# A change to a kernel

A Trainium2 kernel in raw Bass. Each change is traced through the code before it is run; then its result is given, and at the end why.

## The inputs

From the reference program:

~~~python
kernel_name = 'mk_xattn_ffn_d1_seqx_r2_3bbf11'
~~~

The reference program's inputs, by name, type and shape:

~~~text
x: float32 [8, 512, 512]
ctx_1024: float32 [8, 512, 512]
mask_BxS2_bf1: bool [8, 512]
L0_xattn_Wq: float32 [512, 512]
L0_xattn_bq: float32 [512]
L0_xattn_Wk: float32 [512, 512]
L0_xattn_bk: float32 [512]
L0_xattn_Wv: float32 [512, 512]
L0_xattn_bv: float32 [512]
L0_xattn_Wo: float32 [512, 512]
L0_xattn_bo: float32 [512]
L0_ffn_Ws: float32 [512, 8]
L0_ffn_bs: float32 [8]
L0_ffn_W1: float32 [8, 512, 2048]
L0_ffn_b1: float32 [8, 2048]
L0_ffn_W2: float32 [8, 2048, 512]
L0_ffn_b2: float32 [8, 512]
~~~

## The kernel

This version passes the check below. Parts that the changes do not touch are left out, as marked.

~~~python
from contextlib import ExitStack
import concourse.bass as bass
from concourse import mybir
F32 = mybir.dt.float32
F32R = mybir.dt.float32r
BF16 = mybir.dt.bfloat16
F16 = mybir.dt.float16
I32 = mybir.dt.int32
U8 = mybir.dt.uint8
ALU = mybir.AluOpType
ACT = mybir.ActivationFunctionType
AX = mybir.AxisListType
P = 128
QUAD = 32
BANK = 512
MASKED = 2.0 ** 100
class Sem:
    def __init__(self, ctx, nc, name):
        self.sem = ctx.enter_context(nc.semaphore(name))
        self.count = 0
class Queues:
    def __init__(self):
        self.steps = {"pe": [], "act": [], "dve": [], "pool": [], "sp": []}
    def put(self, engine, waits, run, done=None, by=1):
        if done is not None:
            done.count += by
        self.steps[engine].append((list(waits), run, done, by))
        return None if done is None else (done, done.count)
    def emit(self, engine, handle):
        reached = {}
        for waits, run, done, by in self.steps[engine]:
            for sem, value in waits:
# ... lines 33 to 36 left out
            if done is not None:
                last.then_inc(done.sem, by)
def attention_moe_kernel(nc, x, ctx_in, mask, Wq, bq, Wk, bk, Wv, bv, Wo, bo,
                         Ws, bs, W1, b1, W2, b2, out, hn_rows, mask_rows):
    B, S, D = x.shape
    SK = ctx_in.shape[1]
    E = Ws.shape[1]
    F = W1.shape[2]
    DH = QUAD
    H = D // DH
    N = B * S
    K = N // E
    DC = D // P
    TB = S // P
    KT = SK // P
    NT = N // P
    HG = P // DH
    GB = H // HG
# ... lines 55 to 63 left out
    put = q.put
    with ExitStack() as top:
        def sem(name):
            return Sem(top, nc, name)
        def sb(scope, name, shape, dt=F32):
            return scope.enter_context(nc.sbuf_tensor(name, shape, dt))
        NGEN = 6
        ps_att = top.enter_context(nc.psum_tensor("ps_att", [P, BANK], F32))
        ps_den = top.enter_context(nc.psum_tensor("ps_den", [P, BANK], F32))
        ps_gen = [top.enter_context(nc.psum_tensor(f"ps_gen{i}", [P, BANK], F32)) for i in range(NGEN)]
        ident = sb(top, "ident", [P, P])
        probs = sb(top, "probs", [P, NT, E])
# ... lines 76 to 90 left out
        def take_bank():
            i = next(k for k in gen_order if k not in gen_open)
            gen_order.remove(i)
            gen_order.append(i)
            if i in gen_late:
                flush()
            waits, gen_free[i] = gen_free[i], []
            return i, waits
        s_gen = sem("s_gen")
        s_ev_act = sem("s_ev_act")
        s_ev_dve = sem("s_ev_dve")
        def raw(ap):
            return ap.bitcast(F32)
# ... lines 104 to 113 left out
        t_x1_all, t_hn_all = [], []
        with ExitStack() as p1:
# ... lines 116 to 124 left out
            xT = [sb(p1, f"xT_{k}", [P, DC, S], F32R) for k in ("hi", "lo")]
            cT = [sb(p1, f"cT_{k}", [P, DC, SK], F32R) for k in ("hi", "lo")]
# ... lines 127 to 132 left out
            NP_ = 6
            p_ring = [sb(p1, f"p_ring{i}", [P, S]) for i in range(NP_)]
            NX = 4
            x_in = [sb(p1, f"x_in{i}", [P, D]) for i in range(NX)]
            maxes = sb(p1, "maxes", [P, HG * TB])
            nmax = [sb(p1, f"nmax_{k}", [HG * TB, P], F32R) for k in ("hi", "lo")]
            rden = sb(p1, "rden", [P, S])
            att_n = sb(p1, "att_n", [P, S])
            oT = [sb(p1, f"oT_{k}", [P, GB, S], F32R) for k in ("hi", "lo")]
# ... lines 142 to 173 left out
            def store_split(bank, dst, view, bias, t_full, waits, stored, lo_waits=()):
                if bias is None:
                    t_hi = put("act", [t_full] + waits, lambda e: e.activation(dst[0], view, ACT.Copy), s_ev_act)
                else:
                    t_hi = put("act", [t_full, t_bias] + waits, lambda e: e.activation(
                        dst[0], view, ACT.Identity, bias=bias), s_ev_act)
                def lo():
                    w = [t_full, t_hi, *lo_waits] + waits
# ... lines 182 to 194 left out
            def load_tile(kind, b, t):
                engine, sems = ("sp", s_first_in) if b == 0 else ("pool", s_x_in)
# ... lines 197 to 199 left out
                tk = put(engine, x_in_free[slot], lambda e: e.dma_start(x_in[slot][:, :], src), sems[slot], 16)
# ... lines 201 to 205 left out
            def transpose_tile(kind, b, t):
# ... lines 207 to 209 left out
                def run(e):
                    for c in range(DC):
                        last = e.transpose(ps_gen[bank][:, c * P:(c + 1) * P], x_in[slot][:, c * P:(c + 1) * P], ident[:, :])
                    return last
                tf = put("pe", free + [tk, t_ident], run, s_gen)
                x_in_free[slot] = [tf]
                view = ps_gen[bank][:, :].rearrange("p (c t) -> p c t", c=DC)
# ... lines 217 to 236 left out
            def load_weight(w, src):
                def chunk(c):
                    slot = staged[0] % NP_
                    staged[0] += 1
                    t_in = put("sp", stage_free[slot], lambda e: e.dma_start(
# ... lines 242 to 246 left out
            def load_wo(c):
                slot = x_turn[0] % NX
                x_turn[0] += 1
                t_in = put("pool", x_in_free[slot], lambda e: e.dma_start(
# ... lines 251 to 283 left out
            bank, free = take_bank()
# ... lines 285 to 288 left out
            bank, free = take_bank()
# ... lines 290 to 302 left out
            def project_v(b, t):
                bank, free = take_bank()
# ... lines 305 to 319 left out
            def project_qk(w, g):
# ... lines 321 to 330 left out
                def finish(tf):
                    bank = held["bank"]
                    gen_open.discard(bank)
                    gen_order.remove(bank)
                    gen_order.append(bank)
                    (t_xT_read if w == "q" else t_cT_read)[:] = [tf]
                    n = ("q", "k").index(w) * DC + c4
                    store_split(bank, [qk[w, "hi"][:, :], qk[w, "lo"][:, :]], ps_gen[bank][:, :],
                                bias_cols[:, n:n + 1], tf, qk_free[w, "hi"], stack, qk_free[w, "lo"])
                def stack(*parts):
                    order = ("hi", "lo", "hi") if w == "q" else ("hi", "hi", "lo")
                    sems = {"hi": s_stack[k][w], "lo": s_stack_lo[k][w]}
                    for part in ("hi", "lo"):
                        for h in range(HG):
                            for r in range(3):
                                if order[r] != part:
                                    continue
                                put("pool" if w == "k" else "sp", [parts[("hi", "lo").index(part)], t_const] + stack_free[k],
                                    lambda e, h=h, r=r, part=part: e.dma_start(
                                        raw(dst[r * DH:(r + 1) * DH, h, :]), raw(qk[w, part][h * DH:(h + 1) * DH, :])), sems[part], 16)
                    t_hi_out, t_lo_out = [(sm, sm.count) for sm in sems.values()]
# ... lines 352 to 360 left out
                def part(i):
                    free = begin() if i == 0 else []
                    wh, wl = w_hi[w][:, i, cols], w_lo[w][:, i, cols]
                    mh, ml = src[0][:, i, :], src[1][:, i, :]
                    psum = ps_gen[held["bank"]][:, :]
                    def run(e):
                        e.matmul(psum, lhsT=wh, rhs=mh, start=(i == 0), stop=False)
                        e.matmul(psum, lhsT=wh, rhs=ml, start=False, stop=False)
                        return e.matmul(psum, lhsT=wl, rhs=mh, start=False, stop=(i == DC - 1))
                    tiles = t_tr["x" if w == "q" else "c", b]
                    assert len(tiles) == 2 * TB
                    waits = free + tiles + t_w[w] if i == 0 else []
                    tf = put("pe", waits, run, s_gen)
# ... lines 374 to 381 left out
            def row_max(g, h, t):
                bank, free = take_bank()
# ... lines 384 to 391 left out
            def max_rows(g):
                tf, tm = last_max[0]
                bank, free = take_bank()
                tt = put("pe", free + [tm, t_ident], lambda e: e.transpose(
                    ps_gen[bank][0:HG * TB, 0:P], maxes[:, :], ident[:, :]), s_gen)
                maxes_free[:] = [tt]
                view = ps_gen[bank][0:HG * TB, 0:P]
                t_hi = put("act", [tt] + nmax_free, lambda e: e.activation(nmax[0][:, :], view, ACT.Copy, scale=-1.0), s_ev_act)
                def lo():
# ... lines 401 to 417 left out
            def scores(g, kt, h):
                ks, qs = kst[g % NST], qst[g % NST]
                slot = sc_turn[0] % NP_
                bank, free = take_bank()
# ... lines 422 to 439 left out
            def attend(g, kt, psum):
                b, c4 = divmod(g, GB)
                slots = [p_slot[g, kt, h] for h in range(HG)]
                def run(e):
                    for h in range(HG):
                        w = v_sb[:, kt, (c4 * HG + h) * DH:(c4 * HG + h + 1) * DH] if psum is ps_att else ones[:, :]
                        last = e.matmul(psum[h * DH:(h + 1) * DH, :], lhsT=w, rhs=p_ring[slots[h][0]][:, :],
                                        start=(kt == 0), stop=(kt == KT - 1))
                    return last
# ... lines 449 to 467 left out
                def split_output():
                    tn = tr[0]
                    bias = bias_cols[:, 2 * DC + c4:2 * DC + c4 + 1]
                    free = list(oT_free)
                    th = put("act", [tn, t_bias] + free, lambda e: e.activation(
                        oT[0][:, c4, :], att_n[:, :], ACT.Identity, bias=bias), s_oh)
                    def lo():
                        tl = put("dve", [tn, th] + free, lambda e: e.scalar_tensor_tensor(
# ... lines 476 to 494 left out
            def output_sum(b, t, chunks):
# ... lines 496 to 498 left out
                bank, free = held_out[b, t]
                cols = slice(t * P, (t + 1) * P)
                def run(e):
                    for c in chunks:
                        oh, ol = oT[0][:, c, cols], oT[1][:, c, cols]
                        wh, wl = w_hi["o"][:, c, :], w_lo["o"][:, c, :]
                        e.matmul(ps_gen[bank][:, :], lhsT=oh, rhs=wh, start=(c == 0), stop=False)
                        e.matmul(ps_gen[bank][:, :], lhsT=oh, rhs=wl, start=False, stop=False)
                        last = e.matmul(ps_gen[bank][:, :], lhsT=ol, rhs=wh, start=False, stop=(c == GB - 1))
                    return last
                return put("pe", free + t_oT[b, chunks[-1]] + t_w["o"], run, s_gen)
            def output_tile(b, t, chunks=tuple(range(GB))):
# ... lines 511 to 515 left out
                bank, _ = held_out[b, t]
# ... lines 517 to 531 left out
            def route_tile(b, t):
                n = b * TB + t
                slot, th, tsh = t_hn[n]
                bank, free = take_bank()
                def run(e):
                    for c in range(DC):
                        last = e.transpose(ps_gen[bank][:, c * P:(c + 1) * P], x_in[slot][:, c * P:(c + 1) * P], ident[:, :])
                    return last
# ... lines 540 to 546 left out
            def logits_tile(b, t):
                n = b * TB + t
                bank, free = take_bank()
                own = hnT_of(n)
                def run(e):
                    for c in range(DC):
                        last = e.matmul(ps_gen[bank][c * QUAD:(c + 1) * QUAD, 0:P], lhsT=ws_sb[:, c, :], rhs=own[:, c, :],
                                        start=True, stop=True)
                    return last
                tf = put("pe", free + [held_hnT[n], t_bias_in, t_ws0], run, s_gen)
                lgT = own[:, 0, :]
                held_lg[n] = put("act", [tf], lambda e: e.activation(
                    lgT, ps_gen[bank][:, 0:P], ACT.Copy), s_ev_act)
                gen_free[bank] = [held_lg[n]]
            def logits_back(b, t):
                n = b * TB + t
                bank, free = take_bank()
                tf = put("pe", free + [held_lg[n]], lambda e: e.transpose(ps_gen[bank][:, 0:P], hnT_of(n)[:, 0, :], ident[:, :]), s_gen)
                hnT_free[:] = [tf]
                parts = ps_gen[bank][:, 0:P].rearrange("p (c w) -> p w c", w=QUAD)[:, 0:E, :]
                ts = put("dve", [tf], lambda e: e.reduce_sum(probs[:, n, :], parts, AX.X), s_ev_dve)
                gen_free[bank] = [ts]
                tl = put("dve", [ts], lambda e: e.tensor_tensor(probs[:, n, :], probs[:, n, :], bs_b[:, :], ALU.add), s_lg)
                if t == TB - 1:
                    softmax_rows(b, tl)
            def softmax_rows(b, t):
                v = probs[:, b * TB:(b + 1) * TB, :]
                def wide(a):
                    return a[:, :].rearrange("p (t a) -> p t a", a=1).to_broadcast([P, TB, E])
                t = put("dve", [t], lambda e: e.reduce_max(rt_max[:, :], v, AX.X), s_lg)
                t = put("dve", [t], lambda e: e.tensor_tensor(v, v, wide(rt_max), ALU.subtract), s_lg)
                t = put("act", [t], lambda e: e.activation(v, v, ACT.Exp), s_hnT)
                t = put("dve", [t], lambda e: e.reduce_sum(rt_sum[:, :], v, AX.X), s_lg)
                t = put("dve", [t], lambda e: e.reciprocal(rt_sum[:, :], rt_sum[:, :]), s_lg)
                t = put("dve", [t], lambda e: e.tensor_tensor(v, v, wide(rt_sum), ALU.mult), s_lg)
                rows = hn_rows[b * S:(b + 1) * S, D:D + E].rearrange("(t p) e -> p t e", p=P)
                put("sp", [t], lambda e: e.dma_start(rows, v), s_probs_store, 16)
# ... lines 584 to 586 left out
            def place(a, b, steps):
                for k, step in enumerate(steps):
                    places.append((a + (b - a) * (k + 0.5) / len(steps), step))
# ... lines 590 to 607 left out
            for b in range(B - 1):
                at = (b + 1) * GB + 0.5
                for step, shift in ((load_residual, -0.24), (add_bias, -0.12), (output_tile, 0.0), (route_tile, 0.15),
                                    (logits_tile, 0.21), (logits_back, 0.27)):
                    place(at + shift, at + shift + 0.52, each(step, b))
            place(0.0, 0.3, [lambda c=c: load_wo(c) for c in range(DC)])
            place(0.4, 0.85, [lambda c=c: wo_steps[c]() for c in range(DC)])
            places.sort(key=lambda p: p[0])
            for step in project_qk("k", 0) + project_qk("q", 0) + project_qk("k", 1) + project_qk("q", 1) :
                step()
# ... lines 618 to 625 left out
            def fill(time):
# ... lines 627 to 629 left out
                while places and places[0][0] < time:
                    places.pop(0)[1]()
            for i in range(NG):
                for kt in range(KT):
# ... lines 634 to 637 left out
                    fill(time[0])
                    if before[0] >= 0:
                        attend(*before, ps_att)
                    fill(time[1])
                    if before[0] >= 0:
                        attend(*before, ps_den)
                    scores(i, kt, 2)
                    fill(time[2])
                    scores(i, kt, 3)
                    fill(time[3])
                    fill(time[4])
# ... lines 649 to 652 left out
            for t in range(TB):
                add_bias(B - 1, t)
            attend(NG - 1, KT - 1, ps_att)
            attend(NG - 1, KT - 1, ps_den)
            for t in range(TB):
                output_sum(B - 1, t, tuple(range(GB - 1)))
            while soon:
                soon.pop(0)()
            flush()
            for t in range(TB):
                output_tile(B - 1, t, (GB - 1,))
                if t > 0:
                    route_tile(B - 1, t - 1)
                flush()
            route_tile(B - 1, TB - 1)
            for f in (logits_tile, logits_back):
                for t in range(TB):
                    f(B - 1, t)
            t_probs = (s_lg, s_lg.count)
            t_x1_all = [(s_x1_store, s_x1_store.count)]
# ... lines 673 to 842 stand in the diff
            t_in, t_sp = {}, {}
            def load_piece(n):
                ex, j = pieces[n]
                r = n % NR
                w1v = W1[ex, :, j * FB:(j + 1) * FB].rearrange("(c p) f -> p c f", p=P)
                w2v = W2[ex, j * FB:(j + 1) * FB, :].rearrange("(c p) d -> p c d", p=P)
# ... lines 849 to 871 stand in the diff
            def transpose_rows(ex, tt):
                slot = (ex % 2) * TT + tt
                k = tt % 2
                psum = ps_tr[k]
                def run(e):
                    for c in range(DC):
                        last = e.transpose(psum[:, c * P:(c + 1) * P], rows[slot][:, c * P:(c + 1) * P], ident[:, :])
                    return last
                tf = put("pe", tr_free[k] + [t_rows[ex, tt]] + t_part2, run, s_gen)
                view = psum[:, :].rearrange("p (c t) -> p c t", c=DC)
                dst = [d[:, :, tt * P:(tt + 1) * P] for d in hT[ex % 2]]
                th = put("act", [tf] + hT_free[ex % 2], lambda e: e.activation(dst[0], view, ACT.Copy), s_ev_act)
                tl = put("dve", [tf, th] + hT_free[ex % 2], lambda e: e.tensor_tensor(dst[1], view, raw(dst[0]), ALU.subtract), s_ev_dve)
                tr_free[k] = [th, tl]
                t_hT[ex] = [th, tl]
            s_gfree = [[], []]
            t_gel = {}
            def up(ex, j):
                n = ex * NPIECE + j // 2
                w = w1s[n % NS]
                col = slice((j % 2) * P, (j % 2 + 1) * P)
                k = j % 2
                hh = hT[ex % 2]
                tf = put("pe", up_free[k] + [t_sp[n][0]] + t_hT[ex], lambda e: three(
                    ps_up[k][:, :], [((w[0][:, c, col], w[1][:, c, col]), (hh[0][:, c, :], hh[1][:, c, :])) for c in range(DC)], e), s_up)
                if j % 2:
                    split_free[n % NS][0] = [tf]
                if j == NF - 1:
                    hT_free[ex % 2] = [tf]
                bias = b1_cols[:, ex * NF + j:ex * NF + j + 1]
                tg = put("act", [tf, t_b1] + s_gfree[k], lambda e: e.activation(
                    gel[k][:, :], ps_up[k][:, :], ACT.Gelu_apprx_tanh, bias=bias), s_gelu)
                th = put("act", [tf, t_b1] + s_gfree[k], lambda e: e.activation(
                    gel_s[k][0][:, :], ps_up[k][:, :], ACT.Gelu_apprx_tanh, bias=bias), s_gelu)
                up_free[k] = [th]
                tl = put("dve", [th], lambda e: e.tensor_tensor(
                    gel_s[k][1][:, :], gel[k][:, :], raw(gel_s[k][0][:, :]), ALU.subtract), s_gel_lo)
                t_gel[ex, j] = [th, tl]
            def down(ex, j):
# ... lines 911 to 918 stand in the diff
                        e.matmul(ps_y[tt], lhsT=gh, rhs=wh, start=(j == 0), stop=False)
# ... lines 920 to 931 stand in the diff
            t_b2 = {}
            def load_b2(ex):
                k = ex % 2
                t_b2[ex] = put("sp", b2_free[k] + t_part2 + t_part1, lambda e: e.dma_start(
                    b2_b[k][:, :], b2[ex:ex + 1, :].to_broadcast([P, D])), s_b2[k], 16)
            t_added = [list(t_x1_all)]
            def finish(ex, tf):
                k = ex % 2
                before = t_added[0]
# ... lines 941 to 947 stand in the diff
                        y_out[tt][:, :], y_sb[tt][:, :], ACT.Copy, scale=rows[slot][:, D + ex:D + ex + 1]), s_y)
                    y_sb_free[tt] = [to]
                    rows_free[slot] = [to]
                    ta = put("pool", [to] + before, lambda e, tt=tt: e.indirect_dma_start(
                        out_tok, bass.IndirectOffsetOnAxis(ap=idx[:, ex, tt:tt + 1], axis=0),
                        y_out[tt][:, :], None, compute_op=ALU.add), s_add[tt], 16)
                    y_out_free[tt] = [ta]
# ... lines 955 to 970 stand in the diff
            up(0, 0)
            for i, (ex, j) in enumerate(order):
# ... lines 973 to 978 stand in the diff
                        load_piece(n + NR)
                    if n + 2 < len(pieces):
# ... lines 981 to 991 stand in the diff
            def _(e):
                q.emit("sp", e)
            @block.gpsimd
            def _(e):
                q.emit("pool", e)
            @block.scalar
            def _(e):
                q.emit("act", e)
            @block.vector
            def _(e):
                q.emit("dve", e)
            @block.tensor
            def _(e):
                q.emit("pe", e)
_INS = ['x', 'ctx_1024', 'mask_BxS2_bf1', 'L0_xattn_Wq', 'L0_xattn_bq', 'L0_xattn_Wk', 'L0_xattn_bk', 'L0_xattn_Wv',
        'L0_xattn_bv', 'L0_xattn_Wo', 'L0_xattn_bo', 'L0_ffn_Ws', 'L0_ffn_bs', 'L0_ffn_W1', 'L0_ffn_b1', 'L0_ffn_W2',
        'L0_ffn_b2']
def kernel(**inputs):
    import numpy as np
    import concourse.bacc as bacc
# ... lines 1012 to 1014 left out
    for name in _INS:
        a = np.ascontiguousarray(inputs[name])
        arrays[f"in_{name}"] = a
        args.append(nc.dram_tensor(f"in_{name}", a.shape, mybir.dt.from_np(a.dtype), kind="ExternalInput").ap())
# ... lines 1019 to 1026 left out
~~~

## The check

Each version is built for the chip and then run in the instruction-level simulator with its race detector on. The run must end, and the outputs must be finite and agree with the reference within bounds. A version can fail by a data race, a semaphore race, a deadlock, NaN or inf, wrong values, a read of memory that it has not written, or a refusal by the build. The simulator fills memory that was never written with NaN and refuses most reads of bytes that still belong to an earlier tile.

## Change 1, to the kernel above

~~~diff
--- before.py
+++ after.py
@@ -673,170 +673,23 @@
             t_hn_all = [(s, s.count) for s in (s_hn_store, s_probs_store)]
             t_part1 = [(s, s.count) for s in (s_gen, s_st, s_av, s_ev_act, s_ev_dve, s_exp, s_oh, s_ol, s_nrm, s_rd,
                                               s_norm, s_hnT, s_lg, s_x1)] + t_x1_all + t_hn_all
-        gate_stack = top
-        idx = sb(gate_stack, "idx", [P, E, K // P], I32)
-        HALF = E // 2
-        A_N, B_N = QUAD, K // QUAD
-        with ExitStack() as p2:
-            s_go = sem("s_go")
-            pT = sb(p2, "pT", [P, 2 * P])
-            expert_of = sb(p2, "expert_of", [P, E])
-            same = sb(p2, "same", [P, P], BF16)
-            tri = sb(p2, "tri", [P, P], BF16)
-            ones_h = sb(p2, "ones_h", [P, P], BF16)
-            ones_f = sb(p2, "ones_f", [P, P])
-            junk = sb(p2, "junk", [P, 2 * P], BF16)
-            cnt = sb(p2, "cnt", [P, 1], F32)
-            cnt_h = sb(p2, "cnt_h", [P, 1], BF16)
-            thr = sb(p2, "thr", [P, 1], I32)
-            cand = sb(p2, "cand", [P, 1], I32)
-            okc = sb(p2, "okc", [P, 1])
-            thr_d = sb(p2, "thr_d", [P, E])
-            thr_b = sb(p2, "thr_b", [P, E])
-            marks = sb(p2, "marks", [P, 2, NT, E], BF16)
-            tot = [sb(p2, f"tot{i}", [P, 2, NT, E]) for i in range(2)]
-            first = sb(p2, "first", [P, 2, NT, E])
-            slot_f = sb(p2, "slot_f", [P, NT, E])
-            slot_e = sb(p2, "slot_e", [P, NT, E])
-            slot_i = sb(p2, "slot_i", [P, NT, E], I32)
-            sa = sb(p2, "sa", [P, NT, E], I32)
-            sbb = sb(p2, "sbb", [P, NT, E], I32)
-            sa_h = sb(p2, "sa_h", [P, NT, E], F16)
-            sb_h = sb(p2, "sb_h", [P, NT, E], F16)
-            iota = sb(p2, "iota", [P, QUAD], F16)
-            tok = sb(p2, "tok", [P, NT], F16)
-            hot_a = sb(p2, "hot_a", [P, NT * E, A_N], F16)
-            hot_b = sb(p2, "hot_b", [P, NT * E, B_N], F16)
-            s_c2, s_sel, s_cnt, s_tot2 = sem("s_c2"), sem("s_sel"), sem("s_cnt"), sem("s_tot2")
-            def dve(waits, run):
-                return put("dve", waits, run, s_sel)
-            TOK0 = N // 2
-            put("pool", t_part1, lambda e: e.iota(iota[:, :], pattern=[[1, QUAD]], base=0, channel_multiplier=0,
-                                                  allow_small_or_imprecise_dtypes=True), s_c2)
-            put("pool", [(s_c2, s_c2.count)], lambda e: e.iota(tok[:, :], pattern=[[P, NT]], base=-TOK0, channel_multiplier=1,
-                                             allow_small_or_imprecise_dtypes=True), s_c2)
-            put("pool", [(s_c2, s_c2.count)], lambda e: e.memset(ones_h[:, :], 1.0), s_c2)
-            put("pool", [(s_c2, s_c2.count)], lambda e: e.memset(ones_f[:, :], 1.0), s_c2)
-            t = (s_c2, s_c2.count)
-            put("pool", [t], lambda e: e.affine_select(out=tri[:, :], in_=ones_h[:, :], compare_op=ALU.is_ge, fill=0.0,
-                                                       base=0, pattern=[[1, P]], channel_multiplier=-1), s_c2)
-            t_c2 = (s_c2, s_c2.count)
-            t = dve(t_part1, lambda e: e.reduce_max(expert_of[:, :], ident[:, :].rearrange("p (t e) -> p e t", e=E), AX.X))
-            t_same = dve([t], lambda e: e.tensor_copy(
-                same[:, :].rearrange("p (t e) -> p t e", e=E),
-                expert_of[:, :].rearrange("p (a e) -> p a e", a=1).to_broadcast([P, P // E, E])))
-            t_thr0 = dve([], lambda e: e.memset(thr[:, :], 0))
-            bank, free = take_bank()
-            def run(e):
-                for r in range(2):
-                    last = e.transpose(ps_gen[bank][:, r * P:(r + 1) * P],
-                                       probs[:, r * 16:(r + 1) * 16, :].rearrange("p t e -> p (t e)"), ident[:, :])
-                return last
-            t = put("pe", free + t_part1, run, s_gen)
-            t_pT = dve([t], lambda e: e.tensor_copy(pT[:, :], ps_gen[bank][:, 0:2 * P]))
-            t_thr = t_thr0
-            for bit in range(29, -1, -1):
-                t = dve([t_thr], lambda e, bit=bit: e.tensor_single_scalar(cand[:, :], thr[:, :], 1 << bit, ALU.bitwise_or))
-                t = dve([t, t_pT], lambda e: e.tensor_scalar(
-                    junk[:, :], pT[:, :], cand[:, 0:1].bitcast(F32), 0.0, ALU.is_ge, ALU.add, accum_out=cnt[:, :]))
-                t = dve([t], lambda e: e.tensor_copy(cnt_h[:, :], cnt[:, :]))
-                t = put("pe", [t, t_same], lambda e: e.matmul(ps_den[:, 0:1], lhsT=same[:, :], rhs=cnt_h[:, :], start=True, stop=True), s_cnt)
-                t = dve([t], lambda e: e.scalar_tensor_tensor(
-                    okc[:, :], ps_den[:, 0:1], float(K), cand[:, :].bitcast(F32), ALU.is_ge, ALU.mult))
-                t_thr = dve([t], lambda e: e.tensor_tensor(thr[:, :].bitcast(F32), thr[:, :].bitcast(F32), okc[:, :], ALU.max))
-            t = dve([t_thr], lambda e: e.tensor_scalar(thr_d[:, :], ident[:, 0:E], thr[:, 0:1].bitcast(F32), None, ALU.mult))
-            t = put("pe", [t, t_c2], lambda e: e.matmul(ps_den[:, 0:E], lhsT=ones_f[:, :], rhs=thr_d[:, :], start=True, stop=True), s_cnt)
-            t = dve([t], lambda e: e.tensor_copy(thr_b[:, :], ps_den[:, 0:E]))
-            wide_thr = thr_b[:, :].rearrange("p (a e) -> p a e", a=1).to_broadcast([P, NT, E])
-            dve([t], lambda e: e.tensor_tensor(marks[:, 0, :, :], probs[:, :, :], wide_thr, ALU.is_gt))
-            t_marks = dve([], lambda e: e.tensor_tensor(marks[:, 1, :, :], probs[:, :, :], wide_thr, ALU.is_equal))
-            flat = marks[:, :, :, :].rearrange("p m t e -> p (m t e)")
-            t_in = put("pe", [t_marks, t_c2], lambda e: e.matmul(ps_att[:, :], lhsT=tri[:, :], rhs=flat, start=True, stop=True), s_tot2)
-            t_tt = put("pe", [], lambda e: e.matmul(ps_den[:, :], lhsT=ones_h[:, :], rhs=flat, start=True, stop=True), s_tot2)
-            merged = "p m t e -> p (m t e)"
-            t = dve([t_tt], lambda e: e.tensor_copy(tot[0][:, :, :, :].rearrange(merged), ps_den[:, :]))
-            t_first = dve([t], lambda e: e.tensor_copy(first[:, :, :, :], tot[0][:, :, :, :]))
-            t = t_first
-            step, cur = 1, 0
-            while step < NT:
-                a, b_ = tot[cur], tot[1 - cur]
-                dve([t], lambda e, a=a, b_=b_, s=step: e.tensor_copy(b_[:, :, 0:s, :], a[:, :, 0:s, :]))
-                t = dve([], lambda e, a=a, b_=b_, s=step: e.tensor_tensor(
-                    b_[:, :, s:NT, :], a[:, :, s:NT, :], a[:, :, 0:NT - s, :], ALU.add))
-                step, cur = 2 * step, 1 - cur
-            run_tot, rank = tot[cur], tot[1 - cur]
-            t = dve([t], lambda e: e.tensor_tensor(first[:, :, :, :], run_tot[:, :, :, :], first[:, :, :, :], ALU.subtract))
-            t = dve([t, t_in], lambda e: e.tensor_tensor(rank[:, :, :, :].rearrange(merged), ps_att[:, :], first[:, :, :, :].rearrange(merged), ALU.add))
-            above = run_tot[:, 0, NT - 1:NT, :].to_broadcast([P, NT, E])
-            t = dve([t], lambda e: e.tensor_tensor(slot_e[:, :, :], rank[:, 1, :, :], above, ALU.add))
-            t = dve([t], lambda e: e.tensor_tensor(slot_e[:, :, :], slot_e[:, :, :], marks[:, 1, :, :], ALU.mult))
-            t = dve([t], lambda e: e.tensor_tensor(slot_f[:, :, :], rank[:, 0, :, :], marks[:, 0, :, :], ALU.mult))
-            t = dve([t], lambda e: e.tensor_tensor(slot_f[:, :, :], slot_f[:, :, :], slot_e[:, :, :], ALU.add))
-            t = dve([t], lambda e: e.tensor_scalar(slot_i[:, :, :], slot_f[:, :, :], -1.0, None, ALU.add))
-            dve([t], lambda e: e.tensor_single_scalar(sa[:, :, :], slot_i[:, :, :], A_N - 1, ALU.bitwise_and))
-            t = dve([], lambda e: e.tensor_single_scalar(sbb[:, :, :], slot_i[:, :, :], 5, ALU.arith_shift_right))
-            dve([t], lambda e: e.tensor_copy(sa_h[:, :, :], sa[:, :, :]))
-            t = dve([], lambda e: e.tensor_copy(sb_h[:, :, :], sbb[:, :, :]))
-            def spread(a, n):
-                return a[:, :, :].rearrange("p t e -> p (t e)").rearrange("p (c a) -> p c a", a=1).to_broadcast([P, NT * E, n])
-            def count(n):
-                return iota[:, 0:n].rearrange("p (a n) -> p a n", a=1).to_broadcast([P, NT * E, n])
-            t_b = dve([t, t_c2], lambda e: e.tensor_tensor(hot_b[:, :, :], spread(sb_h, B_N), count(B_N), ALU.is_equal))
-            view = hot_b[:, :, :].rearrange("p (t e) b -> p t (e b)", e=E)
-            t_b = dve([t_b], lambda e: e.tensor_tensor(
-                view, view, tok[:, :].rearrange("p (t a) -> p t a", a=1).to_broadcast([P, NT, E * B_N]), ALU.mult))
-            t_a = dve([], lambda e: e.tensor_tensor(hot_a[:, :, :], spread(sa_h, A_N), count(A_N), ALU.is_equal))
-            t_idx = None
-            for hf in range(2):
-                psum = ps_gen[hf]
-                def run(e, hf=hf, psum=psum):
-                    for n in range(NT):
-                        c = slice(n * E + hf * HALF, n * E + (hf + 1) * HALF)
-                        last = e.matmul(psum[:, 0:HALF * B_N], lhsT=hot_a[:, c, :].rearrange("p e a -> p (e a)"),
-                                        rhs=hot_b[:, c, :].rearrange("p e b -> p (e b)"), start=(n == 0), stop=(n == NT - 1))
-                    return last
-                t = put("pe", [t_a, t_b, t_pT], run, s_cnt)
-                for e4 in range(HALF):
-                    for r in range(P // QUAD):
-                        srcv = psum[e4 * QUAD:(e4 + 1) * QUAD, e4 * B_N + r:(e4 + 1) * B_N:P // QUAD]
-                        t_idx = dve([t], lambda e, srcv=srcv, r=r, k=hf * HALF + e4: e.tensor_scalar(
-                            idx[r * QUAD:(r + 1) * QUAD, k, :], srcv, float(TOK0), None, ALU.add))
         FB = 2 * P
         NPIECE = F // FB
         NF = F // P
         TT = K // P
         with ExitStack() as p3:
             NR, NS = 3, 3
+            idx = sb(p3, "idx", [P, E, TT], I32)
             w1_raw = [sb(p3, f"w1_raw{i}", [P, DC, FB]) for i in range(NR)]
             w2_raw = [sb(p3, f"w2_raw{i}", [P, 2, D]) for i in range(NR)]
             w1s = [[sb(p3, f"w1_{k}{i}", [P, DC, FB], F32R) for k in ("hi", "lo")] for i in range(NS)]
             w2s = [[sb(p3, f"w2_{k}{i}", [P, 2, D], F32R) for k in ("hi", "lo")] for i in range(NS)]
             rows = [sb(p3, f"rows{i}", [P, ROW]) for i in range(2 * TT)]
-            hT = [[sb(p3, f"hT_{k}{i}", [P, DC, K], F32R) for k in ("hi", "lo")] for i in range(2)]
-            gel = [sb(p3, f"gel{i}", [P, K]) for i in range(2)]
-            gel_s = [[sb(p3, f"gel_{k}{i}", [P, K], F32R) for k in ("hi", "lo")] for i in range(2)]
-            b2_b = [sb(p3, f"b2_b{i}", [P, D]) for i in range(2)]
-            y_sb = [sb(p3, f"y_sb{i}", [P, D]) for i in range(TT)]
-            y_out = [sb(p3, f"y_out{i}", [P, D]) for i in range(TT)]
             b1_raw = sb(p3, "b1_raw", [P, P])
             b1_cols = sb(p3, "b1_cols", [P, P])
-            t_part2 = [t_idx, (s_cnt, s_cnt.count), (s_tot2, s_tot2.count), t_c2]
             s_w1_in = [sem(f"s_w1_in{i}") for i in range(NR)]
             s_w2_in = [sem(f"s_w2_in{i}") for i in range(NR)]
-            s_b1, s_b2 = sem("s_b1"), [sem(f"s_b2{i}") for i in range(2)]
-            s_split = sem("s_split")
-            s_rows = [sem(f"s_rows{i}") for i in range(2 * TT)]
-            s_up, s_gelu, s_gel_lo, s_down = sem("s_up"), sem("s_gelu"), sem("s_gel_lo"), sem("s_down")
-            s_yb, s_y, s_add = sem("s_yb"), sem("s_y"), [sem(f"s_add{i}") for i in range(TT)]
-            ps_up = ps_gen
-            ps_y = [p[:, :] for p in ps_gen[2:2 + TT]]
-            ps_tr = [ps_att, ps_den]
-            up_free, tr_free = [[], []], [[], []]
-            y_free = [[] for _ in range(TT)]
-            t_b1in = put("sp", t_part2 + t_part1, lambda e: e.dma_start(b1_raw[:, :], b1.rearrange("e (j p) -> (e j) p", p=P)), s_b1, 16)
-            t = put("pe", [t_b1in] + t_part2, lambda e: e.transpose(ps_att[:, 0:P], b1_raw[:, :], ident[:, :]), s_gen)
-            t_b1 = put("dve", [t], lambda e: e.tensor_copy(b1_cols[:, :], ps_att[:, 0:P]), s_ev_dve)
-            tr_free[0] = [t_b1]
+            s_split, s_split_act, s_split_pool = sem("s_split"), sem("s_split_act"), sem("s_split_pool")
             raw_free = [[] for _ in range(NR)]
             split_free = [[[], []] for _ in range(NS)]
             pieces = [(e, j) for e in range(E) for j in range(NPIECE)]
@@ -849,23 +702,183 @@
                 ta = put("sp", raw_free[r], lambda e: e.dma_start(w1_raw[r][:, :, :], w1v), s_w1_in[r], 16)
                 tb = put("sp", raw_free[r], lambda e: e.dma_start(w2_raw[r][:, :, :], w2v), s_w2_in[r], 16)
                 t_in[n] = (ta, tb)
+            def split_early(n):
+                got = []
+                for k, (rw, sp_) in enumerate(((w1_raw[n], w1s[n]), (w2_raw[n], w2s[n]))):
+                    th = put("act", [t_in[n][k]] + t_part1, lambda e, rw=rw, sp_=sp_: e.activation(
+                        sp_[0][:, :, :], rw[:, :, :], ACT.Copy), s_split_act)
+                    tl = put("pool", [th], lambda e, rw=rw, sp_=sp_: e.tensor_tensor(
+                        sp_[1][:, :, :], rw[:, :, :], raw(sp_[0][:, :, :]), ALU.subtract), s_split_pool)
+                    got.append(tl)
+                raw_free[n] = [tl]
+                t_sp[n] = got
             def split_piece(n):
                 r, s = n % NR, n % NS
                 got = []
                 for k, (rw, sp_) in enumerate(((w1_raw[r], w1s[s]), (w2_raw[r], w2s[s]))):
-                    th = put("dve", [t_in[n][k]] + split_free[s][k] + t_part2, lambda e, rw=rw, sp_=sp_: e.tensor_copy(
+                    th = put("dve", [t_in[n][k]] + split_free[s][k], lambda e, rw=rw, sp_=sp_: e.tensor_copy(
                         sp_[0][:, :, :], rw[:, :, :]), s_split)
                     tl = put("dve", [th], lambda e, rw=rw, sp_=sp_: e.tensor_tensor(
                         sp_[1][:, :, :], rw[:, :, :], raw(sp_[0][:, :, :]), ALU.subtract), s_split)
                     got.append(tl)
                 raw_free[r] = [tl]
                 t_sp[n] = got
+            q.steps["sp"].append((t_part1, lambda e: None, None, 0))
+            for n in range(NR):
+                load_piece(n)
+            HALF = E // 2
+            A_N, B_N = QUAD, K // QUAD
+            TOK0 = N // 2
+            STEP_BITS = 2
+            SHIFTS = range(30 - STEP_BITS, -1, -STEP_BITS)
+            NCAND = 1 << STEP_BITS
+            s_c2, s_sel, s_cnt, s_tot2 = sem("s_c2"), sem("s_sel"), sem("s_cnt"), sem("s_tot2")
+            p2 = ExitStack()
+            pT = sb(p2, "pT", [P, 2 * P])
+            expert_of = sb(p2, "expert_of", [P, E])
+            same = sb(p2, "same", [P, P])
+            tri = sb(p2, "tri", [P, P], BF16)
+            ones_h = sb(p2, "ones_h", [P, P], BF16)
+            ones_f = sb(p2, "ones_f", [P, P])
+            junk = sb(p2, "junk", [P, 2 * P], BF16)
+            cnt = sb(p2, "cnt", [P, NCAND])
+            offsets = sb(p2, "offsets", [P, len(SHIFTS), NCAND], I32)
+            steps_of = sb(p2, "steps_of", [P, NCAND], I32)
+            thr = sb(p2, "thr", [P, 1], I32)
+            cand = sb(p2, "cand", [P, NCAND], I32)
+            okc = sb(p2, "okc", [P, NCAND])
+            thr_d = sb(p2, "thr_d", [P, E])
+            thr_b = sb(p2, "thr_b", [P, E])
+            marks = sb(p2, "marks", [P, NT, 2, E], BF16)
+            above = sb(p2, "above", [P, E])
+            slot_f = sb(p2, "slot_f", [P, NT, E])
+            slot_e = sb(p2, "slot_e", [P, NT, E])
+            slot_i = sb(p2, "slot_i", [P, NT, E], I32)
+            sa = sb(p2, "sa", [P, NT, E], I32)
+            sbb = sb(p2, "sbb", [P, NT, E], I32)
+            sa_h = sb(p2, "sa_h", [P, NT * E], F16)
+            sb_h = sb(p2, "sb_h", [P, NT * E], F16)
+            tok = sb(p2, "tok", [P, NT * E], F16)
+            hot_a = sb(p2, "hot_a", [P, NT * E, A_N], F16)
+            hot_b = sb(p2, "hot_b", [P, B_N, NT * E], F16)
+            def dve(waits, run):
+                return put("dve", waits, run, s_sel)
+            def pool(waits, run):
+                return put("pool", waits, run, s_c2)
+            t = pool(t_part1, lambda e: e.iota(tok[:, :].rearrange("p (t e) -> p t e", e=E), pattern=[[P, NT], [0, E]], base=-TOK0,
+                                               channel_multiplier=1, allow_small_or_imprecise_dtypes=True))
+            t_steps = pool([t], lambda e: e.iota(steps_of[:, :], pattern=[[1, NCAND]], base=0, channel_multiplier=0))
+            pool([t], lambda e: e.memset(ones_f[:, :], 1.0))
+            t = pool([t], lambda e: e.memset(ones_h[:, :], 1.0))
+            t_c2 = pool([t], lambda e: e.affine_select(out=tri[:, :], in_=ones_h[:, :], compare_op=ALU.is_ge, fill=0.0,
+                                                       base=0, pattern=[[1, P]], channel_multiplier=-1))
+            t = dve(t_part1, lambda e: e.reduce_max(expert_of[:, :], ident[:, :].rearrange("p (t e) -> p e t", e=E), AX.X))
+            t_same = dve([t], lambda e: e.tensor_copy(
+                same[:, :].rearrange("p (t e) -> p t e", e=E),
+                expert_of[:, :].rearrange("p (a e) -> p a e", a=1).to_broadcast([P, P // E, E])))
+            dve([], lambda e: e.memset(thr[:, :], 0))
+            dve([], lambda e: e.memset(cnt[:, :], float(K)))
+            for k, shift in enumerate(SHIFTS):
+                t_thr = dve([t_steps], lambda e, k=k, shift=shift: e.tensor_single_scalar(
+                    offsets[:, k, :], steps_of[:, :], shift, ALU.logical_shift_left))
+            split_early(0)
+            split_early(1)
+            bank, free = take_bank()
+            def run(e):
+                for r in range(2):
+                    last = e.transpose(ps_gen[bank][:, r * P:(r + 1) * P],
+                                       probs[:, r * 16:(r + 1) * 16, :].rearrange("p t e -> p (t e)"), ident[:, :])
+                return last
+            t = put("pe", free + t_part1, run, s_gen)
+            t_pT = dve([t], lambda e: e.tensor_copy(pT[:, :], ps_gen[bank][:, 0:2 * P]))
+            for k, shift in enumerate(SHIFTS):
+                t = dve([t_thr], lambda e, k=k: e.tensor_tensor(
+                    cand[:, :], offsets[:, k, :], thr[:, :].to_broadcast([P, NCAND]), ALU.bitwise_or))
+                for j in range(1, NCAND):
+                    t_n = dve([t, t_pT], lambda e, j=j: e.tensor_scalar(
+                        junk[:, :], pT[:, :], cand[:, j:j + 1].bitcast(F32), 0.0, ALU.is_ge, ALU.add, accum_out=cnt[:, j:j + 1]))
+                t = put("pe", [t_n, t_same], lambda e: e.matmul(ps_den[:, 0:NCAND], lhsT=same[:, :], rhs=cnt[:, :], start=True, stop=True), s_cnt)
+                t = dve([t], lambda e: e.scalar_tensor_tensor(
+                    okc[:, :], ps_den[:, 0:NCAND], float(K), cand[:, :].bitcast(F32), ALU.is_ge, ALU.mult))
+                t_thr = dve([t], lambda e: e.reduce_max(thr[:, :].bitcast(F32), okc[:, :], AX.X))
+            t = dve([t_thr], lambda e: e.tensor_scalar(thr_d[:, :], ident[:, 0:E], thr[:, 0:1].bitcast(F32), None, ALU.mult))
+            t = put("pe", [t, t_c2], lambda e: e.matmul(ps_den[:, 0:E], lhsT=ones_f[:, :], rhs=thr_d[:, :], start=True, stop=True), s_cnt)
+            t = dve([t], lambda e: e.tensor_copy(thr_b[:, :], ps_den[:, 0:E]))
+            wide_thr = thr_b[:, :].rearrange("p (a e) -> p a e", a=1).to_broadcast([P, NT, E])
+            dve([t], lambda e: e.tensor_tensor(marks[:, :, 0, :], probs[:, :, :], wide_thr, ALU.is_gt))
+            t_marks = dve([], lambda e: e.tensor_tensor(marks[:, :, 1, :], probs[:, :, :], wide_thr, ALU.is_equal))
+            def run(e):
+                for n in range(NT):
+                    last = e.matmul(ps_den[:, 0:E], lhsT=ones_h[:, :], rhs=marks[:, n, 0, :], start=(n == 0), stop=(n == NT - 1))
+                return last
+            t_above = put("pe", [t_marks, t_c2], run, s_tot2)
+            def run(e):
+                e.matmul(ps_att[:, :], lhsT=tri[:, :], rhs=marks[:, :, :, :].rearrange("p t m e -> p (t m e)"), start=True, stop=False)
+                for n in range(NT - 1):
+                    last = e.matmul(ps_att[:, (n + 1) * 2 * E:], lhsT=ones_h[:, :],
+                                    rhs=marks[:, n:n + 1, :, :].rearrange("p t m e -> p t (m e)").to_broadcast([P, NT - 1 - n, 2 * E]),
+                                    start=False, stop=(n == NT - 2))
+                return last
+            t_rank = put("pe", [], run, s_tot2)
+            rank = ps_att[:, :].rearrange("p (t m e) -> p t m e", m=2, e=E)
+            t = dve([t_above], lambda e: e.tensor_copy(above[:, :], ps_den[:, 0:E]))
+            wide_above = above[:, :].rearrange("p (a e) -> p a e", a=1).to_broadcast([P, NT, E])
+            t_e = dve([t, t_rank], lambda e: e.tensor_tensor(slot_e[:, :, :], rank[:, :, 1, :], wide_above, ALU.add))
+            t_f = dve([], lambda e: e.tensor_tensor(slot_f[:, :, :], rank[:, :, 0, :], marks[:, :, 0, :], ALU.mult))
+            t = dve([t_e], lambda e: e.tensor_tensor(slot_e[:, :, :], slot_e[:, :, :], marks[:, :, 1, :], ALU.mult))
+            t = dve([t, t_f], lambda e: e.scalar_tensor_tensor(slot_i[:, :, :], slot_f[:, :, :], -1.0, slot_e[:, :, :], ALU.add, ALU.add))
+            t_a = dve([t], lambda e: e.tensor_single_scalar(sa[:, :, :], slot_i[:, :, :], A_N - 1, ALU.bitwise_and))
+            t_b = dve([], lambda e: e.tensor_single_scalar(sbb[:, :, :], slot_i[:, :, :], 5, ALU.arith_shift_right))
+            t_a = dve([t_a], lambda e: e.tensor_copy(sa_h[:, :], sa[:, :, :].rearrange("p t e -> p (t e)")))
+            t_b = dve([t_b], lambda e: e.tensor_copy(sb_h[:, :], sbb[:, :, :].rearrange("p t e -> p (t e)")))
+            for a in range(A_N):
+                dve([t_a], lambda e, a=a: e.tensor_single_scalar(hot_a[:, :, a], sa_h[:, :], float(a), ALU.is_equal))
+            for n in range(B_N):
+                t_hot = dve([t_b, t_c2], lambda e, n=n: e.scalar_tensor_tensor(
+                    hot_b[:, n, :], sb_h[:, :], float(n), tok[:, :], ALU.is_equal, ALU.mult))
+            t_idx = {}
+            for hf in range(2):
+                psum = ps_gen[hf]
+                def run(e, hf=hf, psum=psum):
+                    for n in range(NT):
+                        c = slice(n * E + hf * HALF, n * E + (hf + 1) * HALF)
+                        last = e.matmul(psum[:, 0:HALF * B_N], lhsT=hot_a[:, c, :].rearrange("p e a -> p (e a)"),
+                                        rhs=hot_b[:, :, c].rearrange("p b e -> p e b"), start=(n == 0), stop=(n == NT - 1))
+                    return last
+                t = put("pe", [t_hot, t_pT], run, s_cnt)
+                for e4 in range(HALF):
+                    for r in range(P // QUAD):
+                        srcv = psum[e4 * QUAD:(e4 + 1) * QUAD, e4 * B_N + r:(e4 + 1) * B_N:P // QUAD]
+                        k = hf * HALF + e4
+                        t_idx[k] = dve([t], lambda e, srcv=srcv, r=r, k=k: e.tensor_scalar(
+                            idx[r * QUAD:(r + 1) * QUAD, k, :], srcv, float(TOK0), None, ALU.add))
+            t_part2 = [t_idx[E - 1], (s_cnt, s_cnt.count), (s_tot2, s_tot2.count), t_c2]
+            p2.close()
+            hT = [[sb(p3, f"hT_{k}{i}", [P, DC, K], F32R) for k in ("hi", "lo")] for i in range(2)]
+            gel = [sb(p3, f"gel{i}", [P, K]) for i in range(2)]
+            gel_s = [[sb(p3, f"gel_{k}{i}", [P, K], F32R) for k in ("hi", "lo")] for i in range(2)]
+            b2_b = [sb(p3, f"b2_b{i}", [P, D]) for i in range(2)]
+            y_sb = [sb(p3, f"y_sb{i}", [P, D]) for i in range(TT)]
+            y_out = [sb(p3, f"y_out{i}", [P, D]) for i in range(TT)]
+            s_b1, s_b2 = sem("s_b1"), [sem(f"s_b2{i}") for i in range(2)]
+            s_rows = [sem(f"s_rows{i}") for i in range(2 * TT)]
+            s_up, s_gelu, s_gel_lo, s_down = sem("s_up"), sem("s_gelu"), sem("s_gel_lo"), sem("s_down")
+            s_yb, s_y, s_add = sem("s_yb"), sem("s_y"), [sem(f"s_add{i}") for i in range(TT)]
+            ps_up = ps_gen
+            ps_y = [p[:, :] for p in ps_gen[2:2 + TT]]
+            ps_tr = [ps_att, ps_den]
+            up_free, tr_free = [[], []], [[], []]
+            y_free = [[] for _ in range(TT)]
+            t_b1in = put("sp", t_part1, lambda e: e.dma_start(b1_raw[:, :], b1.rearrange("e (j p) -> (e j) p", p=P)), s_b1, 16)
+            t = put("pe", [t_b1in] + t_part2, lambda e: e.transpose(ps_att[:, 0:P], b1_raw[:, :], ident[:, :]), s_gen)
+            t_b1 = put("dve", [t], lambda e: e.tensor_copy(b1_cols[:, :], ps_att[:, 0:P]), s_ev_dve)
+            tr_free[0] = [t_b1]
             rows_free = [[] for _ in range(2 * TT)]
             t_rows = {}
             def gather(ex):
                 for tt in range(TT):
                     slot = (ex % 2) * TT + tt
-                    t_rows[ex, tt] = put("pool", rows_free[slot] + [t_idx] + t_hn_all + t_part2, lambda e, slot=slot, tt=tt: e.indirect_dma_start(
+                    t_rows[ex, tt] = put("pool", rows_free[slot] + [t_idx[ex]] + t_hn_all, lambda e, slot=slot, tt=tt: e.indirect_dma_start(
                         rows[slot][:, :], None, hn_rows[:, :], bass.IndirectOffsetOnAxis(ap=idx[:, ex, tt:tt + 1], axis=0)), s_rows[slot], 16)
             hT_free = [[], []]
             t_hT = {}
@@ -911,8 +924,8 @@
                 n = ex * NPIECE + j // 2
                 w = w2s[n % NS]
                 k = j % 2
-                def run(e):
-                    for tt in range(TT):
+                def run(e, tiles=range(TT)):
+                    for tt in tiles:
                         c = slice(tt * P, (tt + 1) * P)
                         gh, gl = gel_s[k][0][:, c], gel_s[k][1][:, c]
                         wh, wl = w[0][:, j % 2, :], w[1][:, j % 2, :]
@@ -920,12 +933,14 @@
                         e.matmul(ps_y[tt], lhsT=gh, rhs=wl, start=False, stop=False)
                         last = e.matmul(ps_y[tt], lhsT=gl, rhs=wh, start=False, stop=(j == NF - 1))
                     return last
-                waits = [w for f in y_free for w in f] if j == 0 else []
-                tf = put("pe", waits + t_gel[ex, j] + [t_sp[n][1]], run, s_down)
+                groups = [[tt] for tt in range(TT)] if j in (0, NF - 1) else [range(TT)]
+                tf = [put("pe", (y_free[g[0]] if j == 0 else []) + t_gel[ex, j] + [t_sp[n][1]],
+                          lambda e, g=g: run(e, g), s_down) for g in groups]
+                done, tf = tf, tf[-1]
                 s_gfree[k] = [tf]
                 if j % 2:
                     split_free[n % NS][1] = [tf]
-                return tf
+                return done
             b2_free = [[], []]
             y_sb_free = [[] for _ in range(TT)]
             y_out_free = [[] for _ in range(TT)]
@@ -941,7 +956,7 @@
                 mine = []
                 for tt in range(TT):
                     slot = k * TT + tt
-                    ty = put("dve", [tf, t_b2[ex]] + y_sb_free[tt], lambda e, tt=tt: e.tensor_tensor(
+                    ty = put("dve", [tf[tt], t_b2[ex]] + y_sb_free[tt], lambda e, tt=tt: e.tensor_tensor(
                         y_sb[tt][:, :], ps_y[tt], b2_b[k][:, :], ALU.add), s_yb)
                     y_free[tt] = [ty]
                     to = put("act", [ty] + y_out_free[tt], lambda e, tt=tt, slot=slot: e.activation(
@@ -955,16 +970,10 @@
                     mine.append(ta)
                 b2_free[k] = [ty]
                 t_added[0] = mine
-            for n in range(NR):
-                if n == 0:
-                    q.steps["sp"].append(([*t_part1, *t_part2], lambda e: None, None, 0))
-                load_piece(n)
             gather(0)
             load_b2(0)
-            split_piece(0)
             for tt in range(TT):
                 transpose_rows(0, tt)
-            split_piece(1)
             gather(1)
             load_b2(1)
             order = [(ex, j) for ex in range(E) for j in range(NF)]
@@ -973,6 +982,8 @@
                 if i + 1 < len(order):
                     up(*order[i + 1])
                 tf = down(ex, j)
+                if j == NF - 1:
+                    finish(ex, tf)
                 if j % 2 == 1:
                     n = i // 2
                     if n + NR < len(pieces):
@@ -981,11 +992,9 @@
                         split_piece(n + 2)
                 if ex + 1 < E and NF - 6 <= j < NF - 2:
                     transpose_rows(ex + 1, j - (NF - 6))
-                if j == NF - 1:
-                    finish(ex, tf)
-                    if ex + 2 < E:
-                        gather(ex + 2)
-                        load_b2(ex + 2)
+                if j == NF - 1 and ex + 2 < E:
+                    gather(ex + 2)
+                    load_b2(ex + 2)
             q.steps["pool"].append((t_added[0], lambda e: None, None, 0))
         with nc.Block() as block:
             @block.sync
~~~

### Trace

1. Hunks in order.
- The old selection block and its `p2` scope go; `idx` moves from `top` to `p3`. `hT`, `gel`, `gel_s`, `b2_b`, `y_sb` and `y_out` move behind `p2.close()`.
- New `split_early` uses `act` and `pool`, with `s_split_act` and `s_split_pool`. `split_piece` loses `t_part2`. Weight loads move ahead of selection.
- Threshold search takes two bits a step: `cand`, `cnt`, `okc` are 4 wide, `offsets` and `steps_of` are new, `same` is F32.
- Ranks accumulate in `ps_att` and totals in `ps_den`. `hot_a`, `hot_b`, `tok` are rebuilt and `t_idx` becomes a dict.
- The b1 load drops `t_part2`; `gather` waits on `t_idx[ex]`.
- `down` returns a list of tickets, `finish` indexes it and runs earlier.
- Initial loads and splits leave the tail.

2. Sizes. `probs[:, r*16:(r+1)*16, :]` for two r, flattened to 128, gives NT=32, E=8. Hence N=4096, K=512, TT=4, B_N=16, DC=4, NF=16. `idx` has the same shape as before, since K // P = TT. Its DVE destination has 4 columns, and the stepped source with step 4 over 16 also has 4.

3. Does `p2` memory collide with tensors allocated over it? Selection tensors take about 35 KB, dominated by `hot_a` 16384 B and `hot_b` 8192 B. The later group takes 32768+4096+8192+4096+8192+8192 = 65536 B, so the peak stays that of the old phase 3. `hT` writes follow a PE transpose with `t_part2`; `b2_b` waits on `t_part2`; `gel` and `y_*` descend from `hT`. `t_part2` holds the last `idx` write, the last `s_cnt` and `s_tot2`, and `t_c2`, so all readers and writers of `p2` are done. Closed by that list.

4. Do the early weight tensors overwrite phase 1? The bare SP step carries `t_part1`, ahead of the six loads. `split_early` waits on `[t_in[n][k]] + t_part1`. `split_piece(2)` waits on `t_in[2]`, whose DMA was issued after that step. None of these buffers is in `p2`, so losing `t_part2` exposes nothing. `rows` is also outside `p2`; `t_idx[ex]` descends from `t_part1`.

5. Slots of the split rings. Pieces 0 and 1 fill `w1s[0]`, `w1s[1]`; n=0 in the loop then calls `split_piece(2)` into slot 2. For n=1, `split_piece(3)` waits on `split_free[0]`, set by PE consumers that had waited on the pool tickets. `load_piece(3)` waits on `raw_free[0]`, the second pool ticket of piece 0, value 2; piece 1 ends at 4. Pool reads after ACT through `[th]`. Operands are SBUF only, which GpSimd may access. The last pieces follow the same ring and are bounded by `len(pieces)`.

6. Threshold search. `SHIFTS` is 28, 26, ..., 0: 15 steps, covering bits 29 to 0. First step: thr=0 and candidates 0, 1<<28, 2<<28, 3<<28. Bit operations are raw on DVE, so they are exact. Column 0 of `cnt` is memset to 512 and never rewritten; summed over 16 equal partitions it is 8192, at least K, so `okc[:,0]` keeps thr. A middle step ORs two clear bits; the last uses offsets 0..3. Counts fall with the candidate, so `reduce_max` of passing ones is the greedy answer. Both matmul operands are now F32 and the counts are small integers.

7. Ordering inside that loop. Three `tensor_scalar` calls for j=1,2,3 wait on the same `t`, yet all write `junk`. Is that write after write unordered? They share the DVE, whose queue the Trainium skill (VectorE: DVE Perf Modes, ScalarE/VectorE strict FIFO in the tensor page) describes as FIFO, with a pipeline drain between operations. The hazard it warns of is a read after write, and `junk` is never read. `cnt[:, j:j+1]` columns are distinct. PE waits on the last of them, and that `s_sel` value also covers the `cnt` memset. Next step's `cnt` writes follow `t_thr`, which follows PE's read. The write order closes by the engine; the detector's treatment of it remains a small risk.

8. Initial values: `offsets` waits on `t_steps`; its last ticket covers both memsets. Pool `ones_f` is covered by the later `t_c2`. `tok` is P*t + p - 2048, from -2048 to 2047, exact in fp16. No unwritten byte is read.

9. Ranks. The first matmul writes all 512 columns of `ps_att` with start=True. For n=0 the next writes columns 16:512 (31*16=496), for n=15 columns 256:512, for n=30 columns 496:512; the broadcast rhs has 31-n copies of 16, which matches. The start clears the bank's bits and sets those of all columns, so each later write adds, as the Trainium skill (PSUM page) states. Tile t receives its own inclusive prefix plus totals of tiles below t. Only the last 16 columns see stop=True; that page says `last_mm` has no observable hardware effect. Reading waits on `t_rank`.

10. Is `ps_den` reused too soon? `t_above` waits on `t_marks`, after the `thr_b` copy read it. While PE fills `ps_att`, DVE reads `ps_den`: different banks. `t_rank` has no waits but stands behind `t_above` on PE, so `marks` is ready.

11. Slots. `slot_i` = slot_f - 1 + slot_e; unmarked tokens give -1, with high part -1, matching no `n`; excess ties give at least 16 and match none. `t_f` runs before the multiply that waits on `t_e`; the sum waits on `[t, t_f]`. `sa_h` and `sb_h` wait on their producers. PE waits on `t_hot`, the last of 48 one-hot writes on `s_sel`. The permuted rhs gives column e*16+b, which `srcv` reads with b = r + 4*tt. slot&31 is the psum row and slot>>5 = b, so idx partition r*32+a, column b//4 is right.

12. `gather(0)` needs only `idx[:, 0, :]`; `t_idx[0]` is overwritten through r=3, thus its last write. Later writes touch other k.

13. `down`: j=0 and j=15 make four puts; others make one over all tiles. At j=0 each group waits on its own `y_free[tt]`. At j=15 `finish` waits on `tf[tt]`, after that tile's last three matmuls; `ps_y[tt]` are separate banks, so tile 1's matmuls do not share a bank with tile 0's read. `s_gfree` uses the last ticket. `finish` precedes `gather(ex+2)`, so `rows_free` is set.

14. Deadlock? `up(next)` at expert end needs a piece whose split was queued at an earlier odd j. `finish` on DVE waits on PE work already queued, and that work needs no later DVE step. No cycle appears.

15. Forecast weighing. No certain fault is found. The riskiest access is the partial-column accumulation into `ps_att`, closed by the full-bank start matmul and `t_rank`; next is the unwaited `junk` overwrite, closed by DVE order. Residual doubt lies in builder acceptance of a three-dimensional moving operand against a flat output, where element counts agree. A pass is expected.

Verdict before the run: it passes the check (chance of passing: 77 in 100).

### Result

The version failed with a data race.

~~~text
RaceCondition: Single-core race (core 0)
WRITE(junk) without proper synchronization with prior op WRITE(junk) which is DVE instruction #1300, but this WRITE is only synchronized with DVE instructions through #1299.
Prior Instruction I-8063 : DVE TensorScalarPtr wait:S[s_sel]>=21 out=[dt.bfloat16@junk_set:[[256, 128], [1, 256]], dt.float32@cnt_set+1:[[4, 128], [1, 1]]] in=[dt.float32@pT_set:[[256, 128], [1, 256]], dt.float32@cand_set+1:[[4, 128], [1, 1]], 0] op0=AluOpType.is_ge reverse0=False op1=AluOpType.add reverse1=False apply_transpose=False is_tensor_scalar_addr=False is_scalar_tensor_tensor=False is_tensor_tensor_scan=False negate_second_output=False  update:S[s_sel]++1
Current Instruction I-8064 : DVE TensorScalarPtr out=[dt.bfloat16@junk_set:[[256, 128], [1, 256]], dt.float32@cnt_set+2:[[4, 128], [1, 1]]] in=[dt.float32@pT_set:[[256, 128], [1, 256]], dt.float32@cand_set+2:[[4, 128], [1, 1]], 0] op0=AluOpType.is_ge reverse0=False op1=AluOpType.add reverse1=False apply_transpose=False is_tensor_scalar_addr=False is_scalar_tensor_tensor=False is_tensor_tensor_scan=False negate_second_output=False  update:S[s_sel]++1
~~~

## Trying a fix

Step 7 raised this unwaited overwrite of `junk` but wrongly closed it by queue order. I-8063 (j=1) and I-8064 (j=2) share the cand ticket, `s_sel>=21`; hence #1300 is uncovered and coverage ends at #1299. Each `tensor_scalar` must wait on its predecessor; j=3 repeats the slip.

~~~diff
--- before.py
+++ after.py
@@ -796,7 +796,7 @@
                     cand[:, :], offsets[:, k, :], thr[:, :].to_broadcast([P, NCAND]), ALU.bitwise_or))
                 for j in range(1, NCAND):
-                    t_n = dve([t, t_pT], lambda e, j=j: e.tensor_scalar(
+                    t = dve([t, t_pT], lambda e, j=j: e.tensor_scalar(
                         junk[:, :], pT[:, :], cand[:, j:j + 1].bitcast(F32), 0.0, ALU.is_ge, ALU.add, accum_out=cnt[:, j:j + 1]))
-                t = put("pe", [t_n, t_same], lambda e: e.matmul(ps_den[:, 0:NCAND], lhsT=same[:, :], rhs=cnt[:, :], start=True, stop=True), s_cnt)
+                t = put("pe", [t, t_same], lambda e: e.matmul(ps_den[:, 0:NCAND], lhsT=same[:, :], rhs=cnt[:, :], start=True, stop=True), s_cnt)
                 t = dve([t], lambda e: e.scalar_tensor_tensor(
                     okc[:, :], ps_den[:, 0:NCAND], float(K), cand[:, :].bitcast(F32), ALU.is_ge, ALU.mult))
~~~

The three counts become a chain on `s_sel`, so every write of `junk` follows a completed one; the next step's first count already follows PE and `t_thr`. PE still waits on the third count. No ticket, count or byte of memory changes, and each wait names an earlier instruction, so no cycle arises. The remaining risk is a second fault in the later ranks or expert phase, which this run did not reach. Chance of passing: 83 in 100.

The patched version passed the check.

The run confirms that the chained counts clear the reported race and that no other fault shows in the check; the patched version was not run on a chip. The patch cures the fault and gives up the unwaited issue of a step's three counts. The cause's "must wait on its predecessor" is too strong: writes to separate bytes need no such wait, so the declaration and indexing of `junk` are another place to mend.

## Why change 1 failed

The rule comes from the message: the detector wants synchronization, such as a semaphore wait, between two DVE writes of the same bytes, though both stand on one queue. It does not ask this of every engine: the matmuls that accumulate into `ps_att` inside one `run` have no semaphore between them, and the patched version passed. The old loop wrote `junk` once per bit, and the next write followed the chain through `cnt_h`, PE, `okc` and `thr`.

On a chip `junk` is never read, so whichever write lands last changes no result. Only the checker objects here; no chip run is shown.

The trace in hindsight. Step 7's FIFO order, DRAIN and unread buffer speak to harm on a chip, not to what the race detector requires. Step 15 repeated the closure as "closed by DVE order".

The printed code showed the detector's demand indirectly: dependent DVE calls carry tickets, as in `t = dve([t], ...)`, and calls left with `[]` write bytes their immediate predecessor does not, such as the two `memset` calls on `thr` and `cnt`. The patched version gives the counts the same form.

To carry over. When one write of a scratch output per step becomes several in a loop with a shared wait, check that each iteration's output, a discarded one included, has its own bytes or is ordered after the previous write by a wait, directly or through a chain, or by an explicit drain: this detector reports an unordered write after write between two DVE instructions even if nothing reads the buffer.
